# A change to a kernel

A Trainium2 kernel in Tile for eight cores. Each change is traced through the code before it is run; then its result is given, and at the end why.

## The inputs

From the reference program:

~~~python
kernel_name = 'mk_prb_d1_jaxref_r8_3b02d2'
~~~

The reference program's inputs, by name, type and shape, before any split over the cores:

~~~text
L0_attn_hidden_states: bfloat16 [2, 512, 512]
L0_attn_in_proj_w: bfloat16 [18560, 512]
L0_attn_conv_w: bfloat16 [10240, 1, 4]
L0_attn_conv_b: bfloat16 [10240]
L0_attn_dt_bias: bfloat16 [128]
L0_attn_A_log: bfloat16 [128]
L0_attn_D: bfloat16 [128]
L0_attn_norm_weight: bfloat16 [8192]
L0_attn_out_proj_w: bfloat16 [512, 8192]
L0_ffn_W: bfloat16 [512, 512]
L0_ffn_b: bfloat16 [512]
L0_ffn_A: bfloat16 [8, 512, 16]
L0_ffn_B: bfloat16 [8, 16, 512]
L0_ffn_p_scores: bfloat16 [8]
~~~

## The kernel

This version passes the check below.

~~~python
import ml_dtypes
import numpy as np
import concourse.bass as bass
from concourse import mybir
ALLC = ("core_a", "core_b", "hbm")
F32 = mybir.dt.float32
BF = mybir.dt.bfloat16
F16 = mybir.dt.float16
AL = mybir.AluOpType
AF = mybir.ActivationFunctionType
AX = mybir.AxisListType
def input_shard_spec():
    return {
        "L0_attn_dt_bias": (ALLC,),
        "L0_attn_A_log": (ALLC,),
        "L0_attn_D": (ALLC,),
        "L0_attn_norm_weight": (ALLC,),
        "L0_attn_out_proj_w": (None, ALLC),
    }
def _consts():
    P = 128
    i = np.arange(P)
    ident = np.eye(P, dtype=np.float32)
    tri = (i[:, None] <= i[None, :]).astype(np.float32)
    low = (i[:, None] > i[None, :]).astype(np.float32)
    tau = (i % 32) // 4
    hh = i % 4
    live = tau < 4
    m01 = -((tau % 2 == 1) & live).astype(np.float32)
    m2 = 0 * m01
    mA = (tau < 2).astype(np.float32)
    mB = ((tau >= 2) & live).astype(np.float32)
    dA = np.stack([mA * (hh == h) for h in range(4)], 1)
    dB = np.stack([mB * (hh == h) for h in range(4)], 1)
    emask = (i[:, None] // 16 == np.arange(8)[None, :]).astype(np.float32)
    cols = np.concatenate([m01[:, None], m2[:, None], mA[:, None], mB[:, None], dA, dB], 1)
    sel = np.zeros((P, 4, 64), np.float32)
    for p in range(P):
        for c in range(4):
            sel[p, c, 16 * c + p % 16] = 1.0
    f = np.concatenate([tri, low, np.ones((P, P)), cols, np.full((P, 2), -0.5), np.full((P, 2), 0.5), emask, np.full((P, 4), -0.5)], 1).astype(np.float32)
    b = np.concatenate([ident, sel.reshape(P, 256), (i[:, None] % 64 == np.arange(64)[None, :]).astype(np.float32)], 1).astype(ml_dtypes.bfloat16)
    return f, b
def kernel(tc, ins, outs):
    nc = tc.nc
    GR = [list(range(8))]
    hid = ins["L0_attn_hidden_states"]
    win = ins["L0_attn_in_proj_w"]
    cw = ins["L0_attn_conv_w"]
    cbias = ins["L0_attn_conv_b"]
    wout = ins["L0_attn_out_proj_w"]
    out = outs[0]
    xf = hid.rearrange("b t d -> (b t) d")
    outf = out.rearrange("b (c R a) o -> b c R a o", c=4, R=8)
    from contextlib import ExitStack
    with ExitStack() as st:
        cst = st.enter_context(tc.sbuf_pool(name="cst", bufs=1))
        mid = st.enter_context(tc.sbuf_pool(name="mid", bufs=1))
        ps = st.enter_context(tc.psum_pool(name="ps", bufs=1))
        def mm(dtype=F32, n=512):
            return ps.tile([128, n], dtype, name="mm", tag="mm", bufs=2)
        flip = [0]
        def ep(dtype=F32, n=512):
            flip[0] = (flip[0] + 1) % 3
            return (mm, cp, cp)[flip[0]](dtype, n)
        def cp(dtype=F32, n=512):
            return ps.tile([128, n], dtype, name="cp", tag="cp", bufs=4)
        st.enter_context(tc.manual_schedule(engines={mybir.EngineType.Pool, mybir.EngineType.SP}))
        early = tc.sbuf_pool(name="early", bufs=1)
        wk = early.__enter__()
        cf, cb = _consts()
        cbt = cst.tile([128, cb.shape[1]], BF, name="cbt")
        xa = wk.tile([128, 8, 512], BF, name="xa")
        for c in range(4):
            (nc.sync if c % 2 == 0 else nc.scalar).dma_start(xa[:, 2 * c:2 * c + 2], xf[c * 256:(c + 1) * 256, :].rearrange("(c p) d -> p c d", p=128))
        nc.sync.dma_start(cbt[:], nc.inline_tensor(cb, name="cb_tab")[:])
        cft = cst.tile([128, cf.shape[1]], F32, name="cft")
        nc.gpsimd.dma_start(cft[:], nc.inline_tensor(cf, name="cf_tab")[:])
        dtb = cst.tile([128, 16], BF, name="dtb")
        nc.gpsimd.dma_start(dtb[:], ins["L0_attn_dt_bias"][:].unsqueeze(0).to_broadcast([128, 16]))
        alb = cst.tile([128, 16], BF, name="alb")
        nc.gpsimd.dma_start(alb[:], ins["L0_attn_A_log"][:].unsqueeze(0).to_broadcast([128, 16]))
        pid = nc.partition_id()
        prow = wk.tile([16, 512], BF, name="prow")
        prb = wk.tile([32, 128], BF, name="prb")
        wbc = cst.tile([128, 4, 256], BF, name="wbc")
        nc.sync.dma_start_transpose(wbc[:, :, 0:128], win[bass.ds(pid * 128 + 16384, 128), :])
        nc.sync.dma_start_transpose(wbc[:, :, 128:256], win[bass.ds(pid * 128 + 17408, 128), :])
        wdt = cst.tile([128, 4, 16], BF, name="wdt")
        nc.sync.dma_start_transpose(wdt[:], win[bass.ds(pid * 16 + 18432, 16), :])
        nc.gpsimd.dma_start(prow[8:9, :], cw[bass.ds(pid * 128 + 8192, 128)].rearrange("(t p) o k -> t (p o k)", p=128))
        nc.gpsimd.dma_start(prow[9:10, :], cw[bass.ds(pid * 128 + 9216, 128)].rearrange("(t p) o k -> t (p o k)", p=128))
        nc.gpsimd.dma_start(prow[0:8, :], cw[bass.ds(pid * 1024, 1024)].rearrange("(t p) o k -> t (p o k)", p=128))
        nc.gpsimd.dma_start(prb[0:8, :], cbias[bass.ds(pid * 1024, 1024)].rearrange("(t p) -> t p", p=128))
        nc.gpsimd.dma_start(prb[8:9, :], cbias[bass.ds(pid * 128 + 8192, 128)].unsqueeze(0))
        nc.gpsimd.dma_start(prb[9:10, :], cbias[bass.ds(pid * 128 + 9216, 128)].unsqueeze(0))
        nc.scalar.dma_start(prb[10:18, :], ins["L0_attn_norm_weight"][:].rearrange("(t p) -> t p", p=128))
        dsk = cst.tile([128, 16], BF, name="dsk")
        nc.scalar.dma_start(dsk[:], ins["L0_attn_D"][:].unsqueeze(0).to_broadcast([128, 16]))
        whs = cst.tile([128, 4, 1024], BF, name="whs")
        wgt = cst.tile([128, 4, 1024], BF, name="wgt")
        for q in range(2):
            nc.sync.dma_start_transpose(wgt[:, :, 512 * q:512 * q + 512], win[bass.ds(pid * 1024 + 512 * q, 512), :])
        for q in range(2):
            nc.sync.dma_start_transpose(whs[:, :, 512 * q:512 * q + 512], win[bass.ds(pid * 1024 + (8192 + 512 * q), 512), :])
        wo = cst.tile([128, 8, 512], BF, name="wo")
        nc.sync.dma_start_transpose(wo[:], wout[:, :])
        trif, lowf, onesf = (cft[:, k * 128:(k + 1) * 128] for k in range(3))
        col = lambda k: cft[:, 384 + k:385 + k]
        emask = cft[:, 400:408]
        neghalf = cft[:, 408:412]
        identb = cbt[:, 0:128]
        pair = cbt[:, 384:448]
        sel = cbt[:, 128:384].rearrange("p (c m) -> p c m", c=4)
        hst2 = mid.tile([128, 8, 2, 516], BF, name="hst2")
        nc.gpsimd.memset(hst2[:, :, :, 0:3], 0.0)
        hpb = wk.tile([128, 4, 516], BF, name="hpb")
        nc.gpsimd.memset(hpb[:, :, 0:3], 0.0)
        aexp = cst.tile([128, 16], F32, name="aexp")
        nc.scalar.activation(aexp[:], alb[:], AF.Exp)
        ars = []
        for b in range(2):
            ar = wk.tile([128, 16, 8, 4], F32, name=f"ar{b}")
            nc.gpsimd.memset(ar[:, :, 4:8], 0.0)
            ars.append(ar)
        xT = cst.tile([128, 4, 1024], BF, name="xT")
        def lnstats(srcs):
            n = len(srcs)
            mv = wk.tile([128, 2, 2], F32, name="mv", bufs=2)
            rs = wk.tile([128, 2], F32, name="rs", bufs=2)
            s6 = wk.tile([128, 6], F32, name="s6", bufs=2)
            nc.vector.bn_stats(s6[:], srcs[0])
            nc.vector.bn_aggr(mv[:, 0], s6[:])
            nc.vector.tensor_single_scalar(rs[:, 0:1], mv[:, 0, 1:2], 1e-5, op=AL.add)
            if n > 1:
                junk = wk.tile([128, 512], F32, name="junk")
                nc.scalar.activation(junk[:], srcs[1], AF.Copy, scale=-1.0 / 512.0, accum_out=mv[:, 1, 0:1])
                nc.scalar.activation(junk[:], srcs[1], AF.Square, bias=mv[:, 1, 0:1], accum_out=mv[:, 1, 1:2])
                nc.vector.tensor_scalar(out=rs[:, 1:2], in0=mv[:, 1, 1:2], scalar1=1.0 / 512.0, scalar2=1e-5, op0=AL.mult, op1=AL.add)
            nc.gpsimd.tensor_tensor(rs[:, 0:n], rs[:, 0:n], neghalf[:, 0:n], AL.pow)
            return mv, rs
        def lnorm(srcs, stats, dsts, evac):
            mv, rs = stats
            res = []
            for j, src in enumerate(srcs):
                xn = wk.tile([128, 512], BF, name="xn", bufs=2)
                nc.vector.tensor_scalar(out=xn[:], in0=src, scalar1=mv[:, j, 0:1], scalar2=rs[:, j:j + 1],
                                        op0=AL.subtract if j == 0 else AL.add, op1=AL.mult)
                pt = ep(BF, 512)
                for k in range(4):
                    nc.tensor.transpose(pt[:, k * 128:(k + 1) * 128], xn[:, k * 128:(k + 1) * 128], identb)
                evac(dsts[j], pt[:].rearrange("p (k t) -> p k t", k=4))
                res.append(xn)
            return res
        def lnapply(g):
            lnorm([xa[:, c] for c in (2 * g, 2 * g + 1)], lnst[g], [xT[:, :, c * 128:(c + 1) * 128] for c in (2 * g, 2 * g + 1)], nc.scalar.copy)
        lnst = {}
        lnst[0] = lnstats([xa[:, c] for c in (0, 1)])
        lnst[1] = lnstats([xa[:, c] for c in (2, 3)])
        lnapply(0)
        lnst[2] = lnstats([xa[:, c] for c in (4, 5)])
        lnapply(1)
        lnst[3] = lnstats([xa[:, c] for c in (6, 7)])
        pcol = cp()
        for m in range(2):
            for ab in range(2):
                for lo in range(2):
                    k = 2 * m + (lo ^ ab)
                    nc.tensor.matmul(pcol[64 * lo:64 * lo + 64, 20 * m + 10 * ab:20 * m + 10 * ab + 10],
                                     prow[0:10, :].rearrange("t (p k) -> t p k", k=4)[:, 64 * ab:64 * ab + 64, k], identb[0:10, 0:10], start=True, stop=True)
        nc.tensor.matmul(pcol[:, 40:58], prb[0:18, :], identb[0:18, 0:18], start=True, stop=True)
        for k in range(4):
            nc.tensor.matmul(pcol[:, 58 + 2 * k:60 + 2 * k], prow[0:10, :].rearrange("t (p k) -> t p k", k=4)[:, :, k], identb[0:10, 8:10], start=True, stop=True)
        pcf = cst.tile([128, 66], F32, name="pcf")
        nc.vector.tensor_copy(pcf[:], pcol[:, 0:66])
        cbf = lambda t: pcf[:, 40 + t:41 + t]
        nwf = lambda t: pcf[:, 50 + t:51 + t]
        dg = cst.tile([128, 8, 4, 64], BF, name="dg")
        dgb = wk.tile([128, 2, 4, 128], BF, name="dgb")
        def diags(eng, t):
            eng.tensor_tensor(dg[:, t], pair.unsqueeze(1).to_broadcast([128, 4, 64]),
                              pcf[:, 0:40].rearrange("p (k t) -> p t k", k=4)[:, t].unsqueeze(2).to_broadcast([128, 4, 64]), AL.mult)
        for t in range(2):
            for k in range(4):
                nc.vector.tensor_scalar(out=dgb[:, t, k], in0=identb, scalar1=pcf[:, 58 + 2 * k + t:59 + 2 * k + t], scalar2=None, op0=AL.mult)
        dcol = cst.tile([128, 8], F32, name="dcol")
        for s in range(2):
            nc.gpsimd.tensor_copy(dcol[64 * s:64 * s + 64], dsk[64 * s:64 * s + 64].rearrange("p (t s) -> p t s", s=2)[:, :, s])
        lnapply(2)
        lnapply(3)
        for t in range(8):
            diags(nc.gpsimd, t)
        dgd = cst.tile([128, 8, 128], BF, name="dgd")
        nc.gpsimd.tensor_tensor(dgd[:], identb.unsqueeze(1).to_broadcast([128, 8, 128]), dcol[:].unsqueeze(2).to_broadcast([128, 8, 128]), AL.mult)
        fx = cst.tile([128, 512], F32, name="fx")
        wf = xa[:, 0:4]
        nc.sync.dma_start_transpose(wf, ins["L0_ffn_W"][:, :])
        xo = xa[:, 6]
        for b in range(2):
            for c in range(4):
                nc.sync.dma_start(xo[64 * b + 16 * c:64 * b + 16 * c + 16],
                                  xf[bass.ds(pid * 16 + (b * 512 + c * 128), 16), :])
        fb = xa[:, 4]
        nc.sync.dma_start(fb, ins["L0_ffn_b"][:].unsqueeze(0).to_broadcast([128, 512]))
        fat = wk.tile([128, 2, 512], BF, name="fat")
        fA = fat[:, 0].rearrange("p (e k r) -> p e k r", e=8, k=4)
        nc.sync.dma_start(fat[:, 0].rearrange("p (e f) -> p e f", e=8), ins["L0_ffn_A"].rearrange("e (p k) r -> p e (k r)", k=4))
        fA2 = fat[:, 1].rearrange("p (k f) -> p k f", k=4)
        fB = xa[:, 5]
        nc.sync.dma_start(fB, ins["L0_ffn_B"].rearrange("e r o -> (e r) o"))
        fp = wk.tile([128, 8], BF, name="fp")
        nc.sync.dma_start(fp[:], ins["L0_ffn_p_scores"][:].unsqueeze(0).to_broadcast([128, 8]))
        def ffn_compute():
            nc.gpsimd.tensor_copy(fA2.rearrange("p k (e r) -> p e k r", e=8), fA)
            xoT = wk.tile([128, 4, 128], BF, name="xoT")
            xoT4 = wk.tile([128, 4, 128], BF, name="xoT4")
            (xn,) = lnorm([xo], lnstats([xo]), [xoT[:]], nc.vector.tensor_copy)
            pt = mm(BF, 512)
            for k in range(4):
                nc.tensor.transpose(pt[:, k * 128:(k + 1) * 128], xn[:].rearrange("p (q k) -> p k q", k=4)[:, k], identb)
            nc.vector.tensor_copy(xoT4[:], pt[:].rearrange("p (k t) -> p k t", k=4))
            pu = mm()
            for k in range(4):
                nc.tensor.matmul(pu[:, 0:128], fA2[:, k], xoT4[:, k], start=(k == 0), stop=(k == 3))
            fpf = wk.tile([128, 1], F32, name="fpf")
            fps = wk.tile([128, 8], F32, name="fps")
            nc.vector.tensor_tensor_reduce(fps[:], fp[:], emask, 1.0, 0.0, AL.mult, AL.add, fpf[:])
            uT = wk.tile([128, 128], BF, name="uT")
            nc.vector.tensor_scalar(out=uT[:], in0=pu[:, 0:128], scalar1=fpf[:], scalar2=None, op0=AL.mult)
            pz = mm()
            for k in range(4):
                nc.tensor.matmul(pz[:], xoT[:, k], wf[:, k], start=(k == 0), stop=(k == 3))
            z = xa[:, 7]
            nc.vector.tensor_tensor(z, pz[:], fb, AL.add)
            pm = mm()
            nc.tensor.matmul(pm[:], uT[:], fB, start=True, stop=True)
            msb = wk.tile([128, 512], BF, name="msb")
            nc.vector.tensor_copy(msb[:], pm[:])
            nrm = wk.tile([128, 4], F32, name="nrm")
            nc.vector.tensor_tensor_reduce(fx[:], z, z, 1.0, 0.0, AL.mult, AL.add, nrm[:, 0:1])
            nc.vector.tensor_tensor_reduce(fx[:], msb[:], msb[:], 1.0, 0.0, AL.mult, AL.add, nrm[:, 1:2])
            nc.gpsimd.tensor_tensor(nrm[:, 0:2], nrm[:, 0:2], cft[:, 398:400], AL.pow)
            nc.vector.tensor_single_scalar(nrm[:, 1:2], nrm[:, 1:2], 1e-6, op=AL.add)
            nc.vector.reciprocal(nrm[:, 2:3], nrm[:, 1:2])
            nc.vector.tensor_scalar(out=nrm[:, 0:1], in0=nrm[:, 0:1], scalar1=0.5, scalar2=nrm[:, 2:3], op0=AL.mult, op1=AL.mult)
            nc.vector.tensor_single_scalar(nrm[:, 3:4], nrm[:, 0:1], 1.0, op=AL.min)
            nc.vector.scalar_tensor_tensor(out=fx[:], in0=msb[:], scalar=nrm[:, 3:4], in1=z, op0=AL.mult, op1=AL.add)
            return nc.vector.tensor_tensor(fx[:], fx[:], xo, AL.add)
        dt = cst.tile([128, 8, 16], F32, name="dt")
        sdo = cst.tile([128, 8, 16], F32, name="sdo")
        dcy = cst.tile([128, 8, 16], F32, name="dcy")
        cdec = cst.tile([128, 8, 16], F32, name="cdec")
        Ls = {}
        def decay_ar(b):
            ar = ars[b]
            av4 = av[:, 4 * b:4 * b + 4].rearrange("p c (i h) -> p (c i) h", h=4).unsqueeze(2).to_broadcast([128, 16, 2, 4])
            nc.vector.tensor_copy(ar[:, :, 0:2], av4)
            nc.vector.tensor_scalar(out=ar[:, :, 2:4], in0=av4, scalar1=-1.0, scalar2=None, op0=AL.mult)
            arc = ar[:].rearrange("p (c i) t h -> p c (i t h)", c=4)
            return arc
        def decay_rows(b, arc):
            pv = cp()
            for c in range(4):
                nc.tensor.matmul(pv[:, c * 128:(c + 1) * 128], arc[:, c], trif, start=True, stop=True)
            t0 = wk.tile([128, 512], F16, name="t0")
            nc.vector.tensor_copy(t0[:], pv[:])
            wv = wk.tile([128, 512], F16, name="wv")
            nc.vector.scalar_tensor_tensor(out=wv[:], in0=t0[:], scalar=col(0), in1=pv[:], op0=AL.mult, op1=AL.add)
            rh = cst.tile([128, 4, 4, 128], F16, name=f"rh{b}")
            for h in range(4):
                nc.vector.tensor_scalar(out=rh[:, :, h], in0=wv[:].rearrange("p (c l) -> p c l", c=4),
                                        scalar1=col(4 + h), scalar2=col(8 + h), op0=AL.mult, op1=AL.add)
            lh = cst.tile([128, 4, 128], F16, name=f"lh{b}")
            nc.vector.tensor_scalar(out=lh[:], in0=wv[:].rearrange("p (c l) -> p c l", c=4),
                                    scalar1=col(3), scalar2=col(2), op0=AL.mult, op1=AL.add)
            return lh, rh
        def decay_exps():
            pa = cp()
            avf = av[:].rearrange("p c h -> p (c h)")
            for n, mat in enumerate((trif, lowf, onesf)):
                nc.tensor.matmul(pa[:, 128 * n:128 * n + 128], mat, avf, start=True, stop=True)
            for n, dst in enumerate((sdo, dcy, cdec)):
                nc.scalar.activation(dst[:].rearrange("p c h -> p (c h)"), pa[:, 128 * n:128 * n + 128], AF.Exp)
        def decay_matrix(b, c):
            lh, rh = lr[b]
            L = mid.tile([128, 16, 128], BF, name="L", bufs=5)
            Ls[b, c] = L
            ng = L[:].bitcast(F16)
            for i in range(4):
                pg = ps.tile([128, 4, 128], F32, name="Y", tag="Y", bufs=2)
                nc.tensor.matmul(pg[:].rearrange("p h l -> p (h l)"), lh[32 * i:32 * i + 32, c], rh[32 * i:32 * i + 32, c].rearrange("p h l -> p (h l)"),
                                 start=True, stop=True)
                if i % 2 == 0:
                    nc.scalar.activation(ng[:, 4 * i:4 * i + 4], pg[:], AF.Relu, scale=-1.0)
                else:
                    nc.vector.tensor_scalar(out=ng[:, 4 * i:4 * i + 4], in0=pg[:], scalar1=-1.0, scalar2=0.0, op0=AL.mult, op1=AL.max)
            nc.scalar.activation(L[:], ng, AF.Exp, scale=-1.0)
        def inproj(w, wcol, b, pool=mm):
            pp = pool()
            for k in range(4):
                nc.tensor.matmul(pp[:], w[:, k, wcol:wcol + 128], xT[:, k, 512 * b:512 * b + 512], start=(k == 0), stop=(k == 3))
            return pp
        def stack(pp, slot):
            ev = (nc.scalar.copy, nc.vector.tensor_copy)[slot % 2]
            ev(hst2[0:64, slot, 0, 3:515], pp[0:64, :])
            ev(hst2[64:128, slot, 1, 3:515], pp[64:128, :])
            nc.gpsimd.tensor_copy(hst2[64:128, slot, 0, 2:514], hst2[0:64, slot, 0, 3:515])
            nc.gpsimd.tensor_copy(hst2[0:64, slot, 1, 2:514], hst2[64:128, slot, 1, 3:515])
        def conv(slot, t, pool=mm):
            pc = pool()
            for m in range(2):
                for ab in range(2):
                    nc.tensor.matmul(pc[64 * ab:64 * ab + 64, :], dg[:, t, 2 * m + ab], hst2[:, slot, ab, 2 * m:2 * m + 512],
                                     start=(m == 0), stop=(m == 1))
            return pc
        bcgall = [mid.tile([128, 8, 10, 128], BF, name=f"bcgall{b}", tag="big", bufs=2) for b in range(2)]
        def bc_in(b):
            for t in range(2):
                pp = inproj(wbc, 128 * t, b, ep)
                (nc.scalar.copy, nc.vector.tensor_copy)[t](hpb[:, 2 * b + t, 3:515], pp[:])
        def bc_conv(b):
            pcs = []
            for t in range(2):
                pc = ep()
                for k in range(4):
                    nc.tensor.matmul(pc[:], dgb[:, t, k], hpb[:, 2 * b + t, k:k + 512], start=(k == 0), stop=(k == 3))
                pcs.append(pc)
            return pcs
        def bc_gram(b, pcs):
            bt = wk.tile([128, 2, 512], BF, name="bt", bufs=2)
            bcg = wk.tile([128, 10, 128], BF, name="bcg", bufs=2)
            for t in range(2):
                nc.scalar.activation(bt[:, t], pcs[t][:], AF.Silu, bias=cbf(8 + t))
            pt = ep(BF, 512)
            for c in range(3):
                nc.tensor.transpose(pt[:, c * 128:(c + 1) * 128], bt[:, 0, c * 128:(c + 1) * 128], identb)
            nc.vector.tensor_copy(bcg[:, 0:3], pt[:, 0:384].rearrange("p (c n) -> p c n", c=3))
            pg = ep()
            for c in range(4):
                nc.tensor.matmul(pg[:, c * 128:(c + 1) * 128], bt[:, 0, c * 128:(c + 1) * 128], bt[:, 1, c * 128:(c + 1) * 128], start=True, stop=True)
            nc.vector.tensor_tensor(bcg[:, 3:7], pg[:].rearrange("p (c n) -> p c n", c=4), trif.unsqueeze(1).to_broadcast([128, 4, 128]), AL.mult)
            nc.vector.tensor_copy(bcg[:, 7:10], bt[:, 1, 128:512].rearrange("p (c n) -> p c n", c=3))
            return bcg
        hst = cst.tile([128, 8, 1024], BF, name="hst")
        gate = cst.tile([128, 8, 1024], BF, name="gate")
        def hs_in(b, t):
            pp = inproj(whs, 128 * t, b, ep if b == 0 else mm)
            stack(pp, t)
        def hs_conv(b, t):
            pc = conv(t, t, ep if b == 0 else mm)
            nc.scalar.activation(hst[:, t, 512 * b:512 * b + 512], pc[:], AF.Silu, bias=cbf(t))
        def gate_in(b, t):
            pp = inproj(wgt, 128 * t, b, ep if b == 0 else mm)
            nc.scalar.activation(gate[:, t, 512 * b:512 * b + 512], pp[:], AF.Silu)
        lr = {}
        bcgf = lambda g: g.rearrange("p a n -> p (a n)")
        with tc.collective(replica_groups=GR, shared_outs=[g[:] for g in bcgall], sems=2) as cc:
            pdt = cp()
            for c in range(8):
                for k in range(4):
                    nc.tensor.matmul(pdt[:, 16 * c:16 * c + 16], xT[:, k, 128 * c:128 * c + 128], wdt[:, k], start=(k == 0), stop=(k == 3))
            dtx = wk.tile([128, 8, 16], F32, name="dtx")
            nc.vector.tensor_tensor(dtx[:], pdt[:, 0:128].rearrange("p (c h) -> p c h", c=8), dtb[:].unsqueeze(1).to_broadcast([128, 8, 16]), AL.add)
            dab = wk.tile([128, 8, 16], F32, name="dab")
            nc.vector.scalar_tensor_tensor(out=dab[:], in0=dtx[:], scalar=-1.0, in1=dtx[:], op0=AL.mult, op1=AL.max)
            nc.scalar.activation(dab[:], dab[:], AF.Exp, scale=-1.0)
            dln = wk.tile([128, 8, 16], F32, name="dln")
            nc.scalar.activation(dln[:], dab[:], AF.Ln, bias=1.0)
            nc.vector.scalar_tensor_tensor(out=dt[:], in0=dtx[:], scalar=0.0, in1=dln[:], op0=AL.max, op1=AL.add)
            av = wk.tile([128, 8, 16], F32, name="av")
            nc.vector.tensor_tensor(av[:], dt[:], aexp[:].unsqueeze(1).to_broadcast([128, 8, 16]), AL.mult)
            nc.vector.tensor_scalar(out=av[:], in0=av[:], scalar1=-1.0, scalar2=-110.0, op0=AL.mult, op1=AL.max)
            bc_in(0)
            bc_in(1)
            pcs = [bc_conv(0), bc_conv(1)]
            rows = [decay_ar(0), decay_ar(1)]
            bcg = bc_gram(0, pcs[0])
            inc0 = cc.remote_dma_broadcast_einops(bcgall[0][:].rearrange("p g a n -> p g (a n)"), bcgf(bcg[:]),
                                                  remote_sem=cc.sems[0], repeat="R p f -> S p R f")
            lr[0] = decay_rows(0, rows[0])
            bcg = bc_gram(1, pcs[1])
            inc1 = cc.remote_dma_broadcast_einops(bcgall[1][:].rearrange("p g a n -> p g (a n)"), bcgf(bcg[:]),
                                                  remote_sem=cc.sems[1], repeat="R p f -> S p R f")
            lr[1] = decay_rows(1, rows[1])
            cc.wait_inc(cc.sems[0], inc0, acquire=[bcgall[0][:]])
            cc.wait_inc(cc.sems[1], inc1, acquire=[bcgall[1][:]])
        for t in range(4):
            gate_in(0, t)
        for t in range(4):
            hs_in(0, t)
        decay_exps()
        for c in range(2):
            decay_matrix(0, c)
            hs_in(0, 4 + 2 * c)
            hs_in(0, 5 + 2 * c)
        for t in range(4, 8):
            gate_in(0, t)
        for t in range(4):
            hs_conv(0, t)
        last = ffn_compute()
        for t in range(4, 8):
            hs_conv(0, t)
        with tc.issue_after(getattr(last, "ins", last)):
            for t in range(8):
                nc.vector.tensor_scalar(out=wo[:, t], in0=wo[:, t], scalar1=nwf(t), scalar2=None, op0=AL.mult)
        early.__exit__(None, None, None)
        wk2 = st.enter_context(tc.sbuf_pool(name="late", bufs=1, reuse_waits="tile"))
        own = wk2.tile([128, 512], BF, name="own")
        hd = lambda ap: ap.rearrange("p (j g) -> p g j", j=2)
        parts = [wk2.tile([128, 4, 512], BF, name=f"part{b}") for b in range(2)]
        St = {}
        Xd = {}
        Po = {}
        Xw = {}
        Sd = {}
        Yo = {}
        Xg = {}
        def lp(b, dtype=F32, n=512):
            return cp(dtype, n) if b == 0 else ep(dtype, n)
        def prep(b, c):
            G = bcgall[b]
            bc = 4 * b + c
            tok = slice(128 * bc, 128 * bc + 128)
            M = Ls[b, c]
            px = lp(b, BF, 1024)
            for t in range(8):
                nc.tensor.transpose(px[:, 128 * t:128 * t + 128], hst[:, t, tok], identb)
            xd = wk2.tile([128, 16, 64], BF, name="xd", bufs=2)
            Xd[b, c] = xd
            if c < 3:
                xw = wk2.tile([128, 16, 64], BF, name="xw")
                Xw[b, c] = xw
            nc.vector.tensor_tensor(xd[:], px[:].rearrange("p (h e) -> p h e", e=64),
                                    dt[:, bc].unsqueeze(2).to_broadcast([128, 16, 64]), AL.mult)
            if c < 3:
                nc.gpsimd.tensor_tensor(xw[:], xd[:], dcy[:, bc].unsqueeze(2).to_broadcast([128, 16, 64]), AL.mult)
            nc.vector.tensor_tensor(M[:].rearrange("p (j g) l -> p j g l", j=2), M[:].rearrange("p (j g) l -> p j g l", j=2),
                                    G[:, :, 3 + c].unsqueeze(1).to_broadcast([128, 2, 8, 128]), AL.mult)
            if c < 3:
                if c > 0:
                    sd = wk2.tile([128, 8, 2, 64], BF, name="sd")
                    nc.gpsimd.tensor_tensor(sd[:], St[b, c][:].rearrange("p g (j e) -> p g j e", j=2),
                                            hd(cdec[:, bc]).unsqueeze(3).to_broadcast([128, 8, 2, 64]), AL.mult)
                    Sd[b, c] = sd
        def states(b, c):
            if c == 3:
                return
            G = bcgall[b]
            xw = Xw[b, c]
            Sn = wk2.tile([128, 8, 128], BF, name="S", bufs=2)
            for q in range(2):
                pst = lp(b)
                for g in range(4):
                    nc.tensor.matmul(pst[:, 128 * g:128 * g + 128], G[:, 4 * q + g, c],
                                     xw[:].rearrange("p (j g) e -> p g j e", j=2)[:, 4 * q + g], start=True, stop=True)
                dstS = Sn[:, 4 * q:4 * q + 4].rearrange("p g e -> p (g e)")
                if c > 0:
                    nc.vector.tensor_tensor(dstS, pst[:], Sd[b, c][:, 4 * q:4 * q + 4].rearrange("p g j e -> p (g j e)"), AL.add)
                else:
                    nc.scalar.copy(dstS, pst[:])
            St[b, c + 1] = Sn
        def yoff(b, c):
            if c == 0:
                return
            G = bcgall[b]
            bc = 4 * b + c
            S = St[b, c]
            yo = wk2.tile([128, 1024], BF, name="yo")
            Yo[b, c] = yo
            for q in range(2):
                py = lp(b)
                for g in range(4):
                    nc.tensor.matmul(py[:, 128 * g:128 * g + 128], G[:, 4 * q + g, 6 + c], S[:, 4 * q + g], start=True, stop=True)
                if b == 0:
                    nc.vector.tensor_tensor(
                        yo[:].rearrange("p (j g e) -> p g j e", j=2, g=8)[:, 4 * q:4 * q + 4],
                        py[:].rearrange("p (g j e) -> p g j e", g=4, j=2),
                        hd(sdo[:, bc])[:, 4 * q:4 * q + 4].unsqueeze(3).to_broadcast([128, 4, 2, 64]), AL.mult)
                else:
                    for g in range(4):
                        for j in range(2):
                            h = 8 * j + 4 * q + g
                            nc.scalar.mul(yo[:, 64 * h:64 * h + 64], py[:, 128 * g + 64 * j:128 * g + 64 * j + 64], sdo[:, bc, h:h + 1])
        def ystage(b, c):
            bc = 4 * b + c
            tok = slice(128 * bc, 128 * bc + 128)
            M, xd, yo = Ls[b, c], Xd[b, c], Yo.get((b, c))
            Ys = [ps.tile([128, 4, 128], F32, name="Y", tag="Y", bufs=2) for _ in range(2)]
            for i in range(8):
                nc.tensor.matmul(Ys[i // 4][:, i % 4], dgd[:, i], hst[:, i, tok], start=(i % 4 == 0), stop=False)
            for i in range(8):
                for s in range(2):
                    h = 2 * i + s
                    nc.tensor.matmul(Ys[i // 4][64 * s:64 * s + 64, i % 4], xd[:, h], M[:, h], start=False, stop=(c == 0 and i % 4 == 3))
            if c > 0:
                for i in range(8):
                    nc.tensor.matmul(Ys[i // 4][:, i % 4], yo[:, 128 * i:128 * i + 128], identb, start=False, stop=(i % 4 == 3))
            xg = wk2.tile([128, 8, 128], BF, name="xg", bufs=2)
            Xg[b, c] = xg
            for q in range(2):
                nc.vector.tensor_tensor(xg[:, 4 * q:4 * q + 4], Ys[q][:], gate[:, 4 * q:4 * q + 4, tok], AL.mult)
        def outp(b, c):
            xg = Xg[b, c]
            pgm = lp(b)
            for i in range(8):
                nc.tensor.matmul(pgm[:, 0:128], xg[:, i], xg[:, i], start=(i == 0), stop=(i == 7))
            po = lp(b)
            for i in range(8):
                nc.tensor.matmul(po[:], xg[:, i], wo[:, i], start=(i == 0), stop=(i == 7))
            Po[b, c] = pgm, po
        def evac(b, c):
            pgm, po = Po[b, c]
            gscr = wk2.tile([128, 128], F32, name="gscr")
            rr = wk2.tile([128, 2], F32, name="rr", bufs=2)
            nc.vector.tensor_tensor_reduce(gscr[:], pgm[:, 0:128], identb, 1.0, 0.0, AL.mult, AL.add, rr[:, 0:1])
            nc.vector.tensor_scalar(out=rr[:, 1:2], in0=rr[:, 0:1], scalar1=1.0 / 1024.0, scalar2=1e-5, op0=AL.mult, op1=AL.add)
            nc.gpsimd.tensor_tensor(rr[:, 1:2], rr[:, 1:2], col(12), AL.pow)
            nc.scalar.mul(parts[b][:, c], po[:], rr[:, 1:2])
        def scatter(cc, b, lo, hi, sem):
            recvp = recvps[b]
            inc = cc.remote_dma_broadcast_einops(recvp[:, lo:hi].rearrange("p c o -> p (c o)"), parts[b][:, lo:hi].rearrange("p c o -> p (c o)"),
                                                 remote_sem=sem, rearrange="R (S a) f -> S (R a) f")
            cc.wait_inc(sem, inc, acquire=[recvp[:, lo:hi]])
        def reduce(b, lo, hi):
            pr = cp()
            rows = slice(64 * b + 16 * lo, 64 * b + 16 * hi)
            for c in range(lo, hi):
                nc.tensor.matmul(pr[rows, :], sel[:, c, 16 * lo:16 * hi], recvps[b][:, c], start=(c == lo), stop=(c == hi - 1))
            nc.vector.tensor_tensor(own[rows], pr[rows], fx[rows], AL.add)
        def gather(cc, b, lo, hi, sem):
            rows = slice(64 * b + 16 * lo, 64 * b + 16 * hi)
            ev = every[rows]
            inc = cc.remote_dma_broadcast_einops(ev, own[rows], remote_sem=sem, repeat="R p f -> S p R f")
            cc.wait_inc(sem, inc, acquire=[ev])
        def store(b, c):
            (nc.sync if c % 2 == 0 or b == 0 else nc.scalar).dma_start(
                outf[b, c].rearrange("R a o -> a R o"), every[64 * b + 16 * c:64 * b + 16 * c + 16])
        recvps = [wk2.tile([128, 4, 512], BF, name=f"recvp{b}") for b in range(2)]
        def fill_a(c):
            if c == 0:
                for t in range(4):
                    hs_in(1, t)
                for t in range(4):
                    hs_conv(1, t)
            elif c == 1:
                decay_matrix(1, 0)
            else:
                for t in range(4 * c - 8, 4 * c - 4):
                    gate_in(1, t)
        def fill_b(c):
            if c == 0:
                decay_matrix(0, 2)
                decay_matrix(0, 3)
            elif c == 1:
                for t in range(4, 8):
                    hs_in(1, t)
                for t in range(4, 8):
                    hs_conv(1, t)
            elif c == 3:
                decay_matrix(1, 1)
        prep(0, 0)
        states(0, 0)
        for c in range(4):
            yoff(0, c)
            if c > 0:
                evac(0, c - 1)
            if c < 3:
                prep(0, c + 1)
            ystage(0, c)
            if c < 3:
                states(0, c + 1)
            fill_a(c)
            outp(0, c)
            fill_b(c)
        prep(1, 0)
        states(1, 0)
        ev = mid.tile([128, 8, 1280], BF, name="every", tag="big", bufs=2)
        every = ev[:, :, 0:512]
        with tc.collective(replica_groups=GR, shared_outs=[recvps[0][:], recvps[1][:], every], sems=6) as cc:
            evac(0, 3)
            scatter(cc, 0, 0, 4, cc.sems[0])
            for c in range(4):
                yoff(1, c)
                if c > 0:
                    evac(1, c - 1)
                if c < 3:
                    prep(1, c + 1)
                if c == 2:
                    reduce(0, 0, 4)
                    gather(cc, 0, 0, 4, cc.sems[1])
                    scatter(cc, 1, 0, 2, cc.sems[2])
                ystage(1, c)
                if c < 3:
                    states(1, c + 1)
                outp(1, c)
                if c < 2:
                    decay_matrix(1, c + 2)
            evac(1, 3)
            reduce(1, 0, 2)
            gather(cc, 1, 0, 2, cc.sems[3])
            scatter(cc, 1, 2, 4, cc.sems[4])
            reduce(1, 2, 4)
            gather(cc, 1, 2, 4, cc.sems[5])
        for b in range(2):
            for c in range(4):
                store(b, c)
~~~

## The check

Each version is built for the chip and then run in the instruction-level simulator with its race detector on. The run must end, and the outputs must be finite and agree with the reference within bounds. A version can fail by a data race, a semaphore race, a deadlock, NaN or inf, wrong values, a read of memory that it has not written, or a refusal by the build. The simulator fills memory that was never written with NaN and refuses most reads of bytes that still belong to an earlier tile. Tile gives a tile its slot at its first write; tiles of one tag take their slots in the order in which the code first writes them, while other ready work may be reordered; a deadlock over slots is found when the kernel is built.

## Change 1, to the kernel above

~~~diff
--- before.py
+++ after.py
@@ -116,27 +116,27 @@
         nc.gpsimd.memset(hst2[:, :, :, 0:3], 0.0)
         hpb = wk.tile([128, 4, 516], BF, name="hpb")
         nc.gpsimd.memset(hpb[:, :, 0:3], 0.0)
-        aexp = cst.tile([128, 16], F32, name="aexp")
-        nc.scalar.activation(aexp[:], alb[:], AF.Exp)
         ars = []
         for b in range(2):
             ar = wk.tile([128, 16, 8, 4], F32, name=f"ar{b}")
             nc.gpsimd.memset(ar[:, :, 4:8], 0.0)
             ars.append(ar)
         xT = cst.tile([128, 4, 1024], BF, name="xT")
-        def lnstats(srcs):
+        def lnstats(srcs, act=False):
             n = len(srcs)
-            mv = wk.tile([128, 2, 2], F32, name="mv", bufs=2)
-            rs = wk.tile([128, 2], F32, name="rs", bufs=2)
-            s6 = wk.tile([128, 6], F32, name="s6", bufs=2)
-            nc.vector.bn_stats(s6[:], srcs[0])
-            nc.vector.bn_aggr(mv[:, 0], s6[:])
-            nc.vector.tensor_single_scalar(rs[:, 0:1], mv[:, 0, 1:2], 1e-5, op=AL.add)
-            if n > 1:
-                junk = wk.tile([128, 512], F32, name="junk")
-                nc.scalar.activation(junk[:], srcs[1], AF.Copy, scale=-1.0 / 512.0, accum_out=mv[:, 1, 0:1])
-                nc.scalar.activation(junk[:], srcs[1], AF.Square, bias=mv[:, 1, 0:1], accum_out=mv[:, 1, 1:2])
-                nc.vector.tensor_scalar(out=rs[:, 1:2], in0=mv[:, 1, 1:2], scalar1=1.0 / 512.0, scalar2=1e-5, op0=AL.mult, op1=AL.add)
+            mv = wk.tile([128, 2, 2], F32, name="mv", bufs=4)
+            rs = wk.tile([128, 2], F32, name="rs", bufs=4)
+            for j in range(1 if act else n):
+                s6 = wk.tile([128, 6], F32, name="s6", bufs=2)
+                nc.vector.bn_stats(s6[:], srcs[j])
+                nc.vector.bn_aggr(mv[:, j], s6[:])
+            if act:
+                junk = wk.tile([128, 512], F32, name="junk", bufs=2)
+                nc.scalar.activation(junk[:], srcs[1], AF.Copy, scale=1.0 / 512.0, accum_out=mv[:, 1, 0:1])
+                nc.scalar.mul(rs[:, 0:1], mv[:, 1, 0:1], -1.0)
+                nc.scalar.activation(junk[:], srcs[1], AF.Square, bias=rs[:, 0:1], accum_out=rs[:, 1:2])
+                nc.scalar.mul(mv[:, 1, 1:2], rs[:, 1:2], 1.0 / 512.0)
+            nc.vector.tensor_single_scalar(rs[:, 0:n], mv[:, 0:n, 1], 1e-5, op=AL.add)
             nc.gpsimd.tensor_tensor(rs[:, 0:n], rs[:, 0:n], neghalf[:, 0:n], AL.pow)
             return mv, rs
         def lnorm(srcs, stats, dsts, evac):
@@ -145,7 +145,7 @@
             for j, src in enumerate(srcs):
                 xn = wk.tile([128, 512], BF, name="xn", bufs=2)
                 nc.vector.tensor_scalar(out=xn[:], in0=src, scalar1=mv[:, j, 0:1], scalar2=rs[:, j:j + 1],
-                                        op0=AL.subtract if j == 0 else AL.add, op1=AL.mult)
+                                        op0=AL.subtract, op1=AL.mult)
                 pt = ep(BF, 512)
                 for k in range(4):
                     nc.tensor.transpose(pt[:, k * 128:(k + 1) * 128], xn[:, k * 128:(k + 1) * 128], identb)
@@ -156,11 +156,11 @@
             lnorm([xa[:, c] for c in (2 * g, 2 * g + 1)], lnst[g], [xT[:, :, c * 128:(c + 1) * 128] for c in (2 * g, 2 * g + 1)], nc.scalar.copy)
         lnst = {}
         lnst[0] = lnstats([xa[:, c] for c in (0, 1)])
-        lnst[1] = lnstats([xa[:, c] for c in (2, 3)])
+        lnst[1] = lnstats([xa[:, c] for c in (2, 3)], True)
         lnapply(0)
-        lnst[2] = lnstats([xa[:, c] for c in (4, 5)])
+        lnst[2] = lnstats([xa[:, c] for c in (4, 5)], True)
         lnapply(1)
-        lnst[3] = lnstats([xa[:, c] for c in (6, 7)])
+        lnst[3] = lnstats([xa[:, c] for c in (6, 7)], True)
         pcol = cp()
         for m in range(2):
             for ab in range(2):
@@ -246,10 +246,13 @@
             nc.vector.tensor_single_scalar(nrm[:, 3:4], nrm[:, 0:1], 1.0, op=AL.min)
             nc.vector.scalar_tensor_tensor(out=fx[:], in0=msb[:], scalar=nrm[:, 3:4], in1=z, op0=AL.mult, op1=AL.add)
             return nc.vector.tensor_tensor(fx[:], fx[:], xo, AL.add)
+        aexp = cst.tile([128, 16], F32, name="aexp")
+        nc.scalar.activation(aexp[:], alb[:], AF.Exp)
         dt = cst.tile([128, 8, 16], F32, name="dt")
         sdo = cst.tile([128, 8, 16], F32, name="sdo")
         dcy = cst.tile([128, 8, 16], F32, name="dcy")
         cdec = cst.tile([128, 8, 16], F32, name="cdec")
+        dtw = cst.tile([128, 2, 16], F32, name="dtw")
         Ls = {}
         def decay_ar(b):
             ar = ars[b]
@@ -281,6 +284,8 @@
                 nc.tensor.matmul(pa[:, 128 * n:128 * n + 128], mat, avf, start=True, stop=True)
             for n, dst in enumerate((sdo, dcy, cdec)):
                 nc.scalar.activation(dst[:].rearrange("p c h -> p (c h)"), pa[:, 128 * n:128 * n + 128], AF.Exp)
+            for b in range(2):
+                nc.vector.tensor_tensor(dtw[:, b], dt[:, 4 * b], dcy[:, 4 * b], AL.mult)
         def decay_matrix(b, c):
             lh, rh = lr[b]
             L = mid.tile([128, 16, 128], BF, name="L", bufs=5)
@@ -432,7 +437,10 @@
                 Xw[b, c] = xw
             nc.vector.tensor_tensor(xd[:], px[:].rearrange("p (h e) -> p h e", e=64),
                                     dt[:, bc].unsqueeze(2).to_broadcast([128, 16, 64]), AL.mult)
-            if c < 3:
+            if c == 0:
+                nc.vector.tensor_tensor(xw[:], px[:].rearrange("p (h e) -> p h e", e=64),
+                                        dtw[:, b].unsqueeze(2).to_broadcast([128, 16, 64]), AL.mult)
+            elif c < 3:
                 nc.gpsimd.tensor_tensor(xw[:], xd[:], dcy[:, bc].unsqueeze(2).to_broadcast([128, 16, 64]), AL.mult)
             nc.vector.tensor_tensor(M[:].rearrange("p (j g) l -> p j g l", j=2), M[:].rearrange("p (j g) l -> p j g l", j=2),
                                     G[:, :, 3 + c].unsqueeze(1).to_broadcast([128, 2, 8, 128]), AL.mult)
@@ -471,7 +479,7 @@
                 py = lp(b)
                 for g in range(4):
                     nc.tensor.matmul(py[:, 128 * g:128 * g + 128], G[:, 4 * q + g, 6 + c], S[:, 4 * q + g], start=True, stop=True)
-                if b == 0:
+                if b == 0 or q == 0:
                     nc.vector.tensor_tensor(
                         yo[:].rearrange("p (j g e) -> p g j e", j=2, g=8)[:, 4 * q:4 * q + 4],
                         py[:].rearrange("p (g j e) -> p g j e", g=4, j=2),
@@ -544,6 +552,7 @@
                     hs_conv(1, t)
             elif c == 1:
                 decay_matrix(1, 0)
+                decay_matrix(1, 1)
             else:
                 for t in range(4 * c - 8, 4 * c - 4):
                     gate_in(1, t)
@@ -557,7 +566,8 @@
                 for t in range(4, 8):
                     hs_conv(1, t)
             elif c == 3:
-                decay_matrix(1, 1)
+                decay_matrix(1, 2)
+                decay_matrix(1, 3)
         prep(0, 0)
         states(0, 0)
         for c in range(4):
@@ -585,16 +595,15 @@
                     evac(1, c - 1)
                 if c < 3:
                     prep(1, c + 1)
+                if c == 1:
+                    reduce(0, 0, 4)
                 if c == 2:
-                    reduce(0, 0, 4)
                     gather(cc, 0, 0, 4, cc.sems[1])
                     scatter(cc, 1, 0, 2, cc.sems[2])
                 ystage(1, c)
                 if c < 3:
                     states(1, c + 1)
                 outp(1, c)
-                if c < 2:
-                    decay_matrix(1, c + 2)
             evac(1, 3)
             reduce(1, 0, 2)
             gather(cc, 1, 0, 2, cc.sems[3])
~~~

### Trace

1. The hunks, in order.
 - `aexp` moves from the top to after `ffn_compute`; same `cst` tile.
 - `lnstats` gains `act`; `mv` and `rs` go from 2 to 4 buffers, `junk` from 1 to 2, and `s6` is now written inside the loop over j. All are in `wk` (pool `early`).
 - `lnorm` always uses `AL.subtract`.
 - Groups 1 to 3 pass `True`.
 - New `dtw`, `[128, 2, 16]` fp32 in `cst`, is written in `decay_exps`.
 - `prep` for c = 0 builds `xw` on VectorE from `px` and `dtw`.
 - `yoff` for b = 1, q = 0 moves to VectorE.
 - `decay_matrix(1, 1)`, `(1, 2)` and `(1, 3)` move earlier (tags `L`, `Y`).
 - `reduce(0, 0, 4)` moves from c = 2 to c = 1 (tag `cp`).

2. The mean and variance algebra. With `act`, Copy scaled by 1/512 accumulates the mean into `mv[:, 1, 0:1]`. `rs[:, 0:1]` then takes minus the mean, Square with that bias accumulates 512 times the variance into `rs[:, 1:2]`, and `mv[:, 1, 1:2]` takes a 512th of it. Does the scratch in `rs` spoil the result? `tensor_single_scalar(rs[:, 0:n], mv[:, 0:n, 1], 1e-5, ...)` overwrites both columns afterwards, and Tile orders that write behind the Square that reads the bias. The mean is now positive in both columns, which matches `op0=AL.subtract`.

3. The other two call shapes. `lnst[0]` runs j = 0 and 1 with `bn_stats` on 512 columns, and both pairs of `mv` are written. The call with `[xo]` has n = 1, so it writes `mv[:, 0]` and reads `mv[:, 0:1, 1]`, shape `[128, 1]`. Nothing unwritten is read.

4. `aexp` and `dtw`. The first read of `aexp` is in the first collective's `av` product, after the moved `nc.scalar.activation(aexp[:], alb[:], AF.Exp)`. `dtw[:, b]` is written in `decay_exps()` after `dcy`; `prep(0, 0)` comes later. Both names are written before use.

5. `xw` at c = 0. The operands are `px` in PSUM (1024 bf16, 2048 bytes, one bank) and `dtw` in SBUF. The Trainium skill's PSUM page allows VectorE at most one tensor input from PSUM; there is one. Value: x·dt·dcy, as before up to rounding. For `yoff`, b = 1, q = 0 covers g 0 to 3 with j 0 and 1, and ScalarE still fills q = 1. Each head is written once.

6. The `L` slots, five of them. First writes run (0,0), (0,1), (0,2), (0,3), (1,0), (1,1), (1,2), (1,3). Does (1,1), now in `fill_a(1)`, wait on something later? It takes the slot of (0,0), last read in `ystage(0, 0)`, one trip earlier. (1,2) and (1,3) in `fill_b(3)` take the slots of (0,1) and (0,2), read in trips 1 and 2. Every release precedes its need. Each `Y` tile is read by ScalarE or VectorE before its slot is needed again, and no `ystage` pair is still open there.

7. The moved `reduce`. It reads `recvps[0]`, acquired by `cc.wait_inc(sem, inc, acquire=...)` in the scatter issued before the loop. At c = 1 it takes one `cp` bank after `evac(1, 0)` has consumed the pair from `outp(1, 0)`, and its own VectorE add releases it. `own` rows 0 to 63 are read only by the gather at c = 2. Semaphore numbers and their order are unchanged, so no cycle appears.

8. Space, since `early` grows. Bytes per partition for `cst`: `cbt` 896, `cft` 412·4 = 1648, `dtb`, `alb`, `dsk`, `dcol` 128, `wbc` 2048, `wdt` 128, `whs`, `wgt`, `wo`, `xT` 32768, `aexp` 64, `pcf` 264, `dg` 4096, `dgd` 2048, `fx` 2048, `dt` to `cdec` 2048, `rh` 8192, `lh` 2048, `hst` and `gate` 32768. Sum 91192.
 `mid`: `hst2` 16512, `L` 20480, `big` 40960. Sum 77952.

9. `early` before the change: `xa` 8192, `prow` 1024, `prb` 256, `hpb` 4128, `ar` 4096, `mv`+`rs`+`s6` 96, `junk` 2048, `xn` 2048, `dgb` 2048, `fat` 2048, `fp` 16, `xoT` and `xoT4` 2048, `fpf`+`fps` 36, `uT` 256, `msb` 1024, `nrm` 16, `t0` and `wv` 2048, `bt` 4096, `bcg` 5120, and `dtx`, `dab`, `dln`, `av` 2048. Sum 42692. The three pools hold 211836 bytes; rounding each tile up to 32 bytes adds 196, giving 212032.

10. The limit. The SBUF page of the Trainium skill gives 224 KiB active less 16 KiB of descriptor scratch, about 208 KiB, or 212992 bytes. The passing code fits with 960 bytes left. The change adds 2048 for the second `junk`, 64 for `mv`, 64 for `rs` and 128 for `dtw`, 2304 in all. The new total is 214336, over by 1344. Without rounding it is 211836 + 2048 + 32 + 16 + 128 = 214060, over by 1068.

11. Could something overlap and save it? `cst` and `mid` stay open to the end, and `early` exits only after the `wo` scaling, so the three coexist. The `late` pool starts after `early.__exit__` and sums to about 36 KiB, so it does not set the peak. No removed tile gives bytes back: `aexp` only moved, and `s6` keeps its two slots. Within a pool each tag has its own slots, so `junk` with two buffers costs its full 4096.

12. Weighing. The arithmetic, `L` order, reduce order and operands all hold. The space overflow is certain if the usable size is 208 KiB as stated; the figure is approximate, and the margin is about 1 KiB. The forecast is that the build runs out of SBUF space in pool `early`, before any instruction is simulated.

Verdict before the run: the build refuses it (chance of passing: 26 in 100).

### Result

The version was refused by the build.

~~~text
ValueError: Not enough space for pool "early" with 43.96875 kb per partition, max_allocated=0 in MemoryType.SB. There was 42.5 kb per partition left
Pool allocated at kernel.py:85
~~~

## Trying a fix

Step 10 found this overflow: pool "early" needs 43.96875 kb (45024 bytes), 42.5 kb (43520) remain, so 1504 bytes must go. The second `junk` slot costs 2048. Since `junk` is only a discarded output, removing that slot suffices and keeps every other part of the change.

~~~diff
--- before.py
+++ after.py
@@ -132,5 +132,5 @@
                 nc.vector.bn_aggr(mv[:, j], s6[:])
             if act:
-                junk = wk.tile([128, 512], F32, name="junk", bufs=2)
+                junk = wk.tile([128, 512], F32, name="junk")
                 nc.scalar.activation(junk[:], srcs[1], AF.Copy, scale=1.0 / 512.0, accum_out=mv[:, 1, 0:1])
                 nc.scalar.mul(rs[:, 0:1], mv[:, 1, 0:1], -1.0)
~~~

With one slot, `early` falls to 42976 bytes and leaves 544 of the 43520. The ScalarE statistics of the next group reuse `junk` after the previous Square; nothing reads it, so no cycle over slots arises, as in the passing kernel. The main risk is a fault hidden behind the allocation, in the moved `reduce` or the earlier `decay_matrix` calls, but their slots are released by earlier work and their operands are ready. Chance of passing: 88 in 100.

The patched version passed the check.

The pass confirms that freeing 2048 bytes lets the pool fit and that no second fault was hidden from the check; the patched version was not run on a chip. The patch cures the overflow. It gives up the second `junk` slot, so one call's discarded outputs must wait for the previous call's. Storing both slots as bf16 would free as many bytes, but no run tested that.

## Why change 1 failed

The SBUF page of the Trainium skill gives about 208 KiB per partition, and pools open together must share it. `cst` and `mid` stay open beside "early", each tag paying for all its slots, padded to 32 bytes. The passing kernel used 212032 of the 212832 bytes that the message implies. That left 800 free against 2304 added, of which the second `junk` slot is 2048; the other 256, for `mv`, `rs` and `dtw`, fit.

On a chip. The build refuses this version, so no program exists and nothing reaches a chip.

The trace in hindsight. The forecast was right, and by the real cause: steps 8 to 10 decided it by adding up the three open pools. Their tile sums hold: 91192, 77952 and 42692 raw, 196 of padding, 2304 added.

Step 10 is false in "The passing code fits with 960 bytes left" (800) and "over by 1344" (1504), because it took the approximate 208 KiB as exact. Its "over by 1068" rests on the same limit and leaves out padding that the message's demand includes. Step 12 repeats this in "the margin is about 1 KiB".

The result settles the doubt over whether the growth exceeds the space. The statistics, the `L` order and the moved `reduce` stand unchanged in the patched version, which passed; that bears out steps 2, 6 and 7 for the check.

To carry over. When a change raises `bufs` or adds a tile in a kernel whose pools nearly fill SBUF, add up every pool open at the same time in bytes, padded to 32 per tile, and treat the 208 KiB limit as approximate: here the space was 160 bytes smaller.
